# A change to a kernel

A Trainium2 kernel in raw Bass. Each change is traced through the code before it is run; then its result is given, and at the end why.

## The inputs

The reference program's inputs, by name, type and shape:

~~~text
x: float32 [100000, 64]
src: int32 [50000]
dst: int32 [50000]
edge_attr_32: float32 [50000, 32]
L1_gnn_W1n: float32 [64, 128]
L1_gnn_b1n: float32 [128]
L1_gnn_W2n: float32 [128, 64]
L1_gnn_b2n: float32 [64]
L1_gnn_W1e: float32 [32, 64]
L1_gnn_b1e: float32 [64]
L1_gnn_W2e: float32 [64, 64]
L1_gnn_b2e: float32 [64]
L1_gnn_res_w: float32 [1]
L1_gnn_dp_scale: float32 [1]
L1_gnn_gamma: float32 [64]
L1_gnn_beta: float32 [64]
~~~

## The kernel

This version passes the check below. Parts that the changes do not touch are left out, as marked.

~~~python
from contextlib import ExitStack
import concourse.bass as bass
from concourse import mybir
F32 = mybir.dt.float32
I32 = mybir.dt.int32
ALU = mybir.AluOpType
ACT = mybir.ActivationFunctionType
AX_X = mybir.AxisListType.X
P = 128
C = 64
CE = 32
N = 100000
E0 = 50000
T = 392
E = T * P
# ... lines 16 to 18 left out
G = 7
NG = T // G
GC = G * C
HALF = T // 2
ZROW = E
# ... lines 24 to 27 left out
TB = 98
NTB = T // TB
# ... lines 30 to 33 left out
class Phase:
    def __init__(self, nc, ctx):
        self.nc, self.ctx, self.sets, self.n, self.kept = nc, ctx, ([], []), -1, {}
        self.names, self.previous = {}, 0
# ... lines 38 to 41 left out
    def sem(self, name):
        if name not in self.names:
            pool, k = self.sets[self.n % 2], len(self.names)
            if k == len(pool):
                pool.append(self.ctx.enter_context(self.nc.semaphore(f"phase{self.n % 2}_{k}")))
            self.names[name] = pool[k]
        return self.names[name]
# ... lines 49 to 55 left out
class Landed:
    def __init__(self, sem):
        self.sem, self.at, self.end = sem, 0, 0
# ... lines 59 to 61 left out
def wait_apart(eng, passed, *waits):
    for sem, value in waits:
        eng.wait_ge(sem, value)
    eng.sem_inc(passed, 1)
class Chain:
    def __init__(self, eng, sem, base=0):
        self.eng, self.sem, self.base, self.n = eng, sem, base, 0
    def do(self, ins):
        ins.then_inc(self.sem, 1)
        self.n += 1
# ... lines 72 to 79 left out
def reused(i, b, n):
    return later(i) or b >= n
def bcast(ap, n):
    return ap.unsqueeze(2).to_broadcast([ap.shape[0], ap.shape[1], n])
def program(nc, x, src, dst, attr_t, w1n, b1n, w2n, b2n, w1e, b1e, w2e, b2e, res_w, dp_scale, gamma, beta, out):
    with ExitStack() as ctx:
        def sb(name, shape, dt=F32):
            return ctx.enter_context(nc.sbuf_tensor(name, shape, dt))
        def psum(name, shape):
            return ctx.enter_context(nc.psum_tensor(name, shape, F32))
        def dram(name, shape):
            return nc.dram_tensor(name, shape, F32).ap()
        ph = Phase(nc, ctx)
        keyrow = [dram(f"keyrow{a}", [E]) for a in range(2)]
        count = [dram(f"count{j}", [NP, 1]) for j in range(4)]
        node_tab = dram("node_tab", [NP, 8])
        e_feat = dram("e_feat", [E, C])
# ... lines 97 to 102 stand in the diff
        xd = dram("xd", [E, C])
        ident = sb("ident", [P, P])
        strict = sb("strict", [P, P])
        lower = sb("lower", [P, P])
        upper = sb("upper", [P, P])
        ones_row = sb("ones_row", [1, P])
        zeros = sb("zeros", [P, NC])
        res_col = sb("res_col", [P, 1])
# ... lines 111 to 115 left out
        after = sb("after", [P, 2, T])
        skey_col = sb("skey_col", [P, 2, T])
        rdeg = sb("rdeg", [P, 2, T])
        TS = T + 2 * G
        hop1_idx = sb("hop1_idx", [P, TS], I32)
        src_idx = sb("src_idx", [P, TS], I32)
# ... lines 122 to 137 stand in the diff
                a = a.bitcast(dt)
            if len(shape) == 2:
                a = a.rearrange("p (a b) -> p a b", a=shape[0])
            if len(shape) == 3:
                a = a.rearrange("p (a b c) -> p a b c", a=shape[0], b=shape[1])
            return a
        bank = [psum(f"bank{k}", [P, 512]) for k in range(8)]
        class Norm:
            def __init__(self, name, n):
                self.n = n
                self.s_var, self.s_root, self.s_shift, self.s_out = (
                    ph.sem(f"{name}_{what}") for what in ("var", "root", "shift", "out"))
                self.bs, self.m, self.d, self.r, self.b = take(n, 6), take(n), take(n), take(n), take(n)
            def stats(self, c, rows, k):
                if not isinstance(k, int) or k:
                    c.eng.wait_ge(self.s_out, k)
                for j in range(self.n):
                    ins = nc.vector.bn_stats(self.bs[:, j, :], rows[:, j, :])
# ... lines 156 to 176 left out
            def apply(self, act, rows, to, func, k, cols=None):
                cols = range(self.n) if cols is None else cols
                if cols[0] == 0:
                    act.wait_ge(self.s_shift, k + 1)
                for j in cols:
                    ins = nc.scalar.activation(to[:, j, :], rows[:, j, :], func, scale=self.r[:, j:j + 1],
                                               bias=self.b[:, j:j + 1])
                if cols[-1] == self.n - 1:
                    ins.then_inc(self.s_out, 1)
# ... lines 186 to 188 left out
        def keys():
            ph.next()
            s_in, s_conv, s_turn, s_col, s_row = (ph.sem(n) for n in ("k_in", "k_conv", "k_turn", "k_col", "k_row"))
            s_zero, s_clear, s_const, s_par = (ph.sem(n) for n in ("k_zero", "k_clear", "k_const", "k_par"))
# ... lines 193 to 195 left out
            with nc.Block() as block:
                @block.sync
                def _(sp):
                    ph.clear_previous(sp)
                    for a, arr in enumerate((src, dst)):
                        sp.dma_start(raw[:, a, :].rearrange("p (b e) -> p b e", b=NTB),
                                     arr.rearrange("(b p e) -> p b e", b=NTB, p=TB)).then_inc(s_in, 16)
                    sp.dma_start(res_col[:], res_w.unsqueeze(0).to_broadcast([P, 1])).then_inc(s_par, 16)
                    sp.dma_start(dp_col[:], dp_scale.unsqueeze(0).to_broadcast([P, 1])).then_inc(s_par, 16)
                    sp.dma_start(gamma_b[:], gamma.unsqueeze(0).to_broadcast([P, C])).then_inc(s_par, 16)
                    sp.dma_start(beta_b[:], beta.unsqueeze(0).to_broadcast([P, C])).then_inc(s_par, 16)
                    sp.wait_ge(s_zero, 1)
# ... lines 208 to 212 left out
                    for a in range(2):
                        sp.dma_start(keyrow[a].rearrange("(b p e) -> p b e", b=NTB, p=TB),
                                     rowf[:, a, :].rearrange("p (b e) -> p b e", b=NTB)).then_inc(s_row, 16)
# ... lines 216 to 219 left out
                def _(pool):
                    nc.gpsimd.memset(zeros[:], 0.0).then_inc(s_zero, 1)
# ... lines 222 to 234 left out
                def _(dve):
                    dve.wait_ge(s_in, 32)
                    for a in range(2):
                        nc.vector.tensor_copy(rowf[:, a, :], raw[:, a, :]).then_inc(s_conv, 1)
                    for a in range(2):
                        dve.wait_ge(s_turn, NTB * (a + 1))
                        nc.vector.tensor_copy(key[:, a, :], bank[a][:, 0:T]).then_inc(s_col, 1)
                    dve.wait_ge(s_col, 2)
                @block.tensor
                def _(pe):
                    pe.wait_ge(s_conv, 2)
                    pe.wait_ge(s_const, 9)
                    for a in range(2):
                        for b in range(NTB):
                            nc.tensor.transpose(bank[a][:, b * TB:(b + 1) * TB], rowf[:, a, b * P:(b + 1) * P],
                                                ident[0:TB, 0:TB]).then_inc(s_turn, 1)
        def ranks():
# ... lines 252 to 264 left out
            got = take(2, 4)
# ... lines 266 to 269 left out
            with nc.Block() as block:
                @block.sync
                def _(sp):
                    ph.clear_previous(sp)
                    def load(i, b):
                        if later(i):
                            sp.wait_ge(s_pair, i * 16 + 8 * b - 8)
                        for a in range(2):
                            for h in range(2):
                                sp.dma_start(kr[:, b, 2 * a + h, :],
                                             keyrow[a].rearrange("(h s e) -> h s e", h=2, e=P)
                                             [h, bass.ds(i * 2 + b, 1), :].to_broadcast([P, P])
                                             ).then_inc(s_row[b], 16)
# ... lines 283 to 317 left out
                def _(dve):
                    def pairs(s, uses, b, first):
# ... lines 320 to 357 left out
        def edge_mlp():
            ph.next()
            s_w, s_hid, s_z, s_act, s_mm, s_out = (ph.sem(n) for n in ("e_w", "e_hid", "e_z", "e_act", "e_mm", "e_out"))
            s_in = [ph.sem(f"e_in{b}") for b in range(2)]
# ... lines 362 to 366 left out
            b2 = take(C, parts=1)
# ... lines 368 to 372 left out
            with nc.Block() as block:
                @block.sync
                def _(sp):
# ... lines 376 to 380 left out
                    def load(i):
                        for b in range(2):
                            g = i * 2 + b
                            if later(i):
                                sp.wait_ge(s_z, g - 1)
                            sp.dma_start(at[b], attr_t[:, bass.ds(g * (G * P), G * P)]).then_inc(s_in[b], 16)
# ... lines 387 to 410 left out
                def _(act):
                    act.wait_ge(s_w, 64)
                    def bias(i):
                        for b in range(2):
# ... lines 415 to 417 left out
                            for h in range(2):
                                ins = nc.scalar.activation(z[b][:, h, :], bank[2 * b + h][0:C, 0:GC], ACT.Identity,
# ... lines 420 to 446 left out
        def offsets():
            ph.next()
            s_in, s_dve, s_pe, s_out = (ph.sem(n) for n in ("o_in", "o_dve", "o_pe", "o_out"))
# ... lines 450 to 454 left out
            with nc.Block() as block:
                @block.sync
                def _(sp):
                    ph.clear_previous(sp)
                    for j in range(4):
                        sp.dma_start(cnt[:, j, :], count[j].rearrange("(p c) o -> p (c o)", p=P)).then_inc(s_in, 16)
                    sp.wait_ge(s_dve, 18)
# ... lines 462 to 464 left out
                def _(pe):
                    pe.wait_ge(s_dve, 12)
# ... lines 467 to 469 left out
                def _(dve):
                    c = Chain(dve, s_dve)
                    dve.wait_ge(s_in, 64)
                    halves = cnt.rearrange("p (a h) c -> p a h c", a=2)
# ... lines 474 to 498 left out
        def records():
            ph.next()
            s_dve, s_stage, s_ready, s_fill = (ph.sem(n) for n in ("d_dve", "d_stage", "d_ready", "d_fill"))
# ... lines 502 to 507 left out
            got = [take(2, G, 8) for _ in range(2)]
# ... lines 509 to 513 left out
            with nc.Block() as block:
                @block.sync
                def _(sp):
                    ph.clear_previous(sp)
                    def load(i):
                        for b in range(2):
                            if later(i):
                                sp.wait_ge(put_out[b].sem, i * (16 * 2 * G))
                            sp.dma_start(drec[b][:, :, 8:DW], e_view[i * 2 + b]).then_inc(s_feat[b], 16)
                    turns(sp, NG // 2, load)
                @block.gpsimd
                def _(pool):
# ... lines 526 to 545 left out
                    for b in range(2):
                        pool.wait_ge(put_out[b].sem, 16 * 2 * G * (NG // 2))
                @block.vector
                def _(dve):
                    def stage(g, b):
                        nc.vector.tensor_scalar(gidx[b], key[:, :, bass.ds(g * G, G)], 1.0, None, ALU.mult).then_inc(s_stage, 1)
                    def group(i, b, half, n0, again):
                        c = Chain(dve, s_dve, n0)
                        g = i * 2 + b
                        cols = bass.ds(g * G, G)
# ... lines 556 to 560 left out
                        for a, rec in ((0, srec[b]), (1, drec[b])):
                            own = got[b][:, a, :, 3 * a:3 * a + 3]
# ... lines 563 to 586 left out
                            row = nc.vector.tensor_scalar(f[:, :, 3], f[:, :, 3], float(ZROW), None, ALU.add)
# ... lines 588 to 590 left out
                            else:
                                row.then_inc(s_ready, 1)
# ... lines 593 to 611 left out
                    with dve.Fori(mid, NG // 2 - 1) as i:
                        both(1, mid)(i)
                    for b in range(2):
                        i = NG // 2 - 1
                        n = group(i, b, 1, (i - mid) * 2 * per[1] + mid * 2 * per[0] + b * per[1], False)
# ... lines 617 to 629 stand in the diff
                    ph.clear_previous(sp)
                    for m, r in zip(meta, (s_rec, d_rec)):
                        sp.dma_start(m[:, :, 0:5], r[:, 0:5].rearrange("(t p) f -> p t f", p=P)).then_inc(s_in, 16)
                    sp.wait_ge(s_rows, 2 * NTB)
                    for a in range(2):
                        sp.dma_start(skey[a].rearrange("(b p e) -> p b e", b=NTB, p=TB),
                                     rows[:, a, :].rearrange("p (b e) -> p b e", b=NTB)).then_inc(s_put, 16)
# ... lines 637 to 645 stand in the diff
                    for a in range(2):
                        for b in range(NTB):
                            nc.tensor.transpose(bank[4 * a + b][0:TB, 0:P], skey_col[:, a, b * TB:(b + 1) * TB],
                                                ident[:]).then_inc(s_turn, 1)
                @block.vector
                def _(dve):
                    c = Chain(dve, s_dve)
# ... lines 653 to 659 stand in the diff
                        c.do(nc.vector.tensor_copy(end_idx[:, a, 0:T], meta[a][:, :, 3]))
                        c.do(nc.vector.tensor_copy(scat_idx[:, a, 0:T], meta[a][:, :, 4]))
                        for t in (end_idx[:, a, :], scat_idx[:, a, :], (hop1_idx, src_idx)[a][:, :]):
                            c.do(nc.vector.memset(t[:, T:TS], 0))
                    c.do(nc.vector.tensor_copy(dst_idx[:, 0:T], meta[1][:, :, 0]))
                    c.do(nc.vector.memset(dst_idx[:, T:TS], 0))
                    for a in range(2):
                        for b in range(NTB):
# ... lines 668 to 675 stand in the diff
                                    ).then_inc(s_sel, 1)
        def load_keys(sp, a, g, keys_all, sem):
            sp.dma_start(keys_all.rearrange("p k e -> p (k e)"),
# ... lines 679 to 716 stand in the diff
        assert NT * TURN == NG and NDC == 4 * NT and DCH % G == 0
        def hop(a, source, idx, norm=False, fresh=False, to_table=None, to_nodes=None, dense=None):
            ph.next()
            s_kr = [ph.sem(f"h_kr{b}") for b in range(2)]
            got_in = [ph.landed(f"got{b}", 16 * G * (NG // NB)) for b in range(NB)]
            s_st = [ph.sem(f"h_st{b}") for b in range(2)]
            put_out = [ph.landed(f"put{b}", 16 * G * (NG // 2) if to_nodes is not None else 0) for b in range(2)]
            s_dve, s_stage, s_sel, s_tab, s_acc, s_scat, s_sidx = (
# ... lines 725 to 727 left out
            cursor[0] = 0
            got = [take(G, C) for _ in range(NB)]
            gidx = [take(G, dt=I32) for _ in range(NB)]
            kr = [take(G, P) for _ in range(2)]
# ... lines 732 to 738 stand in the diff
                nln = Norm("nl", DCH)
                gb, bb = (t[:].unsqueeze(1).to_broadcast([P, DCH, C]) for t in (gamma_b, beta_b))
                _, _, v1, vo = node_chunks()
# ... lines 742 to 748 left out
            with nc.Block() as block:
                @block.sync
                def _(sp):
                    ph.clear_previous(sp)
                    def load(i, b, g):
# ... lines 754 to 759 stand in the diff
                            sp.dma_start(cur, v1[i + dense * NT]).then_inc(s_nin, 16)
                        if dense is not None and b == 2 and later(i):
                            sp.wait_ge(s_ndone, i)
                            sp.dma_start(vo[i + (dense * NT - 1)], res).then_inc(s_nout, 16)
                    groups(sp, load)
                    if dense is not None:
                        sp.wait_ge(s_ndone, NT)
                        sp.dma_start(vo[dense * NT + NT - 1], res).then_inc(s_nout, 16)
                        sp.wait_ge(s_nout, 16 * NT)
                @block.scalar
                def _(act):
                    if to_table is not None:
# ... lines 772 to 784 stand in the diff
                                s = b // 2
                                rows, to, func = ((cur, h, ACT.Relu), (h, h, ACT.Identity), (res, h, ACT.Relu),
                                                  (res, h, ACT.Relu))[s]
                                nln.apply(act, rows, to, func, i * 4 + s,
                                          range(k * (DCH // G), (k + 1) * (DCH // G)))
                            if k == 3 and reused(i, b, 1):
                                store(i, b, g)
# ... lines 792 to 797 stand in the diff
                            act.wait_ge(s_st[b], 16 * (NG // 2))
                @block.gpsimd
                def _(pool):
# ... lines 801 to 808 left out
                    def gather(i, b, g):
                        wait_apart(pool, passed, (s_stage, g + 1),
                                   *([sums.summed(g - (NB - 1))] if reused(i, b, NB) else []))
                        for k in range(G):
# ... lines 813 to 815 left out
                            ).then_inc(got_in[b % NB].sem, 16)
# ... lines 817 to 819 left out
                    if to_nodes is not None:
                        for b in range(2):
                            scatter(NG - 2 + b, b)
                        for b in range(2):
                            pool.wait_ge(put_out[b].sem, put_out[b].end)
                @block.tensor
                def _(pe):
# ... lines 827 to 839 stand in the diff
                    def stage(g, b):
                        nc.vector.tensor_scalar(gidx[b % NB], idx[:, bass.ds(g * G, G)], 1.0, None, ALU.mult
                                                ).then_inc(s_stage, 1)
# ... lines 843 to 862 stand in the diff
                                                    ).then_inc(s_scat, 1)
                    def finish_chunk(i):
                        nln.done(dve, i * 4 + 3)
                        nc.vector.scalar_tensor_tensor(res, h, 0.25, res, ALU.mult, ALU.add).then_inc(s_ndone, 1)
# ... lines 867 to 891 left out
                    def turn(i):
                        nd = Chain(dve, s_ndve, i * (4 + 4 * Norm.STEPS))
                        for b in range(TURN):
                            g = i * TURN + b
                            dve.wait_ge(s_kr[b % 2], uses(i, b, 2) * 16 + 16)
                            if reused(i, b, 2):
                                dve.wait_ge(*sums.summed(g - 1))
                            select(a, g, kr[b % 2], sel[b % 2], s_sel)
                            dve.wait_ge(got_in[b % NB].sem, uses(i, b, NB) * (16 * G) + (got_in[b % NB].at + 16 * G))
# ... lines 901 to 916 left out
                    sums.start(dve)
                    stage(0, 0)
                    stage(1, 1)
                    turns(dve, NT, turn)
                    post(NT - 1, TURN - 1, NG - 1)
# ... lines 922 to 928 stand in the diff
            ph.next()
            s_in = [ph.sem(f"n_in{b}") for b in range(2)]
            s_out = [ph.sem(f"n_out{b}") for b in range(2)]
            s_dve, s_done, s_add = (ph.sem(n) for n in ("n_dve", "n_done", "n_add"))
# ... lines 933 to 938 left out
            with nc.Block() as block:
                @block.sync
                def _(sp):
                    ph.clear_previous(sp)
                    def load(i):
                        for b in range(2):
                            if later(i):
                                sp.wait_ge(s_out[b], i * 16)
                            sp.dma_start(cur[b], vx[i * 2 + b]).then_inc(s_in[b], 16)
                            sp.dma_start(zz[b], vz[i * 2 + b]).then_inc(s_in[b], 16)
                    turns(sp, NDC // 2, load)
                @block.vector
                def _(dve):
                    def front(i, b):
                        c = Chain(dve, s_dve, i * (2 * Norm.STEPS) + b * Norm.STEPS)
                        dve.wait_ge(s_in[b], i * 32 + 32)
                        ln[b].stats(c, cur[b], i)
                        ln[b].shift(dve, i)
                    def back(i, b):
                        ln[b].done(dve, i)
                        nc.vector.tensor_tensor(h[b], h[b], zz[b], ALU.add).then_inc(s_add, 1)
# ... lines 960 to 990 left out
        def mlp_layer():
# ... lines 992 to 996 left out
            (s_w, s_dve, s_dve_out, s_fin, s_stage, s_sel, s_h, s_turn, s_ht, s_z, s_zb, s_hid, s_xt, s_msg, s_o, s_out,
             s_zero) = (ph.sem("m_" + n) for n in (
# ... lines 999 to 1001 left out
            w1, w2, b1, b2 = take(P, parts=C), take(C), take(1), take(C, parts=1)
# ... lines 1003 to 1005 left out
            msg = [take(G, C) for _ in range(2)]
# ... lines 1007 to 1010 left out
            flat = acc[:].rearrange("p t d -> p (t d)")
            def room(k, width):
                return flat[:, k * 2 * GC:(k + 1) * 2 * GC].rearrange("p (r d) -> p r d", d=width)
# ... lines 1014 to 1020 stand in the diff
            fview = d_rec.rearrange("(g k p) f -> g p k f", k=G, p=P)
            oview = xd.rearrange("(g k p) f -> g p k f", k=G, p=P)
            def slots(eng, body):
# ... lines 1024 to 1029 left out
            def age(i, b, n):
                return reused(i, b, n) if not isinstance(i, int) or i < NT else n > b
            with nc.Block() as block:
                @block.sync
                def _(sp):
                    ph.clear_previous(sp)
                    sp.dma_start(w1, w1n).then_inc(s_w, 16)
                    sp.dma_start(w2, w2n).then_inc(s_w, 16)
                    sp.dma_start(b1, b1n.unsqueeze(1)).then_inc(s_w, 16)
                    sp.dma_start(b2, b2n.unsqueeze(0)).then_inc(s_w, 16)
                    def load(i, b, g):
# ... lines 1041 to 1046 stand in the diff
                    def turn(i):
                        for b in range(TURN):
                            load(i, b, i * TURN + b)
                    turns(sp, NT, turn)
# ... lines 1051 to 1066 left out
                def _(pe):
                    pe.wait_ge(s_w, 64)
                    def first(i, b, g):
                        wait_apart(pe, ph.sem("passed_pe"), (s_h, g + 1), *([(s_ht, g)] if reused(i, b, 1) else []))
                        for k in range(G):
                            half = bank[k // 4][0:C, (k % 4) * P:(k % 4 + 1) * P]
                            mm = nc.tensor.transpose(half, h[b % 4][:, k, :], ident[:])
                        mm.then_inc(s_turn, 1)
                        pe.wait_ge(s_ht, g + 1)
                        if reused(i, b, 1):
                            pe.wait_ge(s_zb, g)
                        for r in range(2):
                            mm = nc.tensor.matmul(bank[2 + r][:, 0:GC], w1, ht[:, r, :], start=True, stop=True)
                        mm.then_inc(s_z, 1)
                    def second(i, b, g):
# ... lines 1082 to 1084 left out
                        for k in range(G):
                            t = xt[:, k * C:(k + 1) * C]
                            nc.tensor.matmul(t, hid[:, k * P:(k + 1) * P], w2, start=True, stop=False)
                            mm = nc.tensor.matmul(t, ones_row[:], b2, start=False, stop=True)
                        mm.then_inc(s_xt, 1)
# ... lines 1090 to 1098 stand in the diff
                        if age(i, b, 0):
                            first(i, b, g)
                        if age(i, b, 1):
                            add_up(i, b - 1, g - 1)
                    slots(pe, slot)
                @block.scalar
                def _(act):
                    act.wait_ge(s_w, 64)
# ... lines 1107 to 1113 stand in the diff
                        if reused(i, b, 1):
                            act.wait_ge(s_z, g)
                        fl = ht.rearrange("p r e -> p (r e)")
                        nc.scalar.activation(fl[:, 0:4 * P], bank[0][0:C, :], ACT.Copy)
                        nc.scalar.activation(fl[:, 4 * P:G * P], bank[1][0:C, 0:3 * P], ACT.Copy).then_inc(s_ht, 1)
                        act.wait_ge(s_z, g + 1)
                        if reused(i, b, 1):
                            act.wait_ge(s_hid, g)
                        for r in range(2):
                            ins = nc.scalar.activation(zb[:, r, :], bank[2 + r][:, 0:GC], ACT.Identity, bias=b1)
                        ins.then_inc(s_zb, 1)
# ... lines 1125 to 1137 stand in the diff
                        if age(i, b, 3):
                            act.wait_ge(s_out, g - 2)
                            act.dma_start(oview[g - 3], o[(b - 3) % 2]).then_inc(s_st[(b - 3) % 2], 16)
                    slots(act, slot)
                    for b in range(2):
                        act.wait_ge(s_st[b], 16 * (NG // 2))
                @block.vector
                def _(dve):
                    def stage(g, b):
                        cols = bass.ds(g * G, G)
                        nc.vector.tensor_scalar(gidx[b % 4][:, 0, :], src_idx[:, cols], 1.0, None, ALU.mult
                                                ).then_inc(s_zero, 1)
                        nc.vector.tensor_scalar(gidx[b % 4][:, 1, :], dst_idx[:, cols], 1.0, None, ALU.mult
                                                ).then_inc(s_stage, 1)
                    def first(i, b, g):
                        dve.wait_ge(s_kr[b % 2], i * (16 * TURN // 2) + (b // 2 * 16 + 16))
                        if reused(i, b, 4):
                            dve.wait_ge(*sums.summed(g - 3))
                        select(1, g, kr[b % 2], sel[b % 4], s_sel)
                        dve.wait_ge(got_in[b].sem, i * (32 * G) + (got_in[b].at + 32 * G))
                        ln_in.stats(Chain(dve, s_dve, g * Norm.STEPS), got[b], g)
                        stage(g + 2, b + 2)
                    def second(i, b, g):
# ... lines 1161 to 1164 left out
                        nc.vector.scalar_tensor_tensor(hid, zf, SLOPE, zf, ALU.mult, ALU.max).then_inc(s_hid, 1)
                    def messages(i, b, g):
                        dve.wait_ge(s_xt, g + 1)
                        dve.wait_ge(s_fe[b % 2], i * (16 * TURN // 2) + (b // 2 * 16 + 16))
                        nc.vector.tensor_tensor(msg[b % 2], xt[:, 0:GC].rearrange("p (k d) -> p k d", k=G), fe[b % 2],
                                                ALU.mult).then_inc(s_msg, 1)
                    def third(i, b, g):
# ... lines 1172 to 1181 stand in the diff
                        c = Chain(dve, s_fin, g * 2)
                        c.do(nc.vector.tensor_tensor(o[b % 2], o[b % 2], gb, ALU.mult))
                        c.wait()
                        c.do(nc.vector.tensor_tensor(o[b % 2], o[b % 2], bb, ALU.add))
# ... lines 1186 to 1207 left out
                    dve.wait_ge(s_out, NG)
        DG = 2 * G
        ND = T // DG
        def between(update, final):
            ph.next()
            s_in = [ph.sem(f"b_in{b}") for b in range(2)]
            s_dve, s_cols, s_h, s_done = (ph.sem("b_" + n) for n in ("dve", "cols", "h", "done"))
# ... lines 1215 to 1226 left out
            s_st = [p.sem if final else ph.sem(f"b_st{b}") for b, p in enumerate(put_out)]
# ... lines 1228 to 1233 left out
            with nc.Block() as block:
                @block.sync
                def _(sp):
                    ph.clear_previous(sp)
                    def load(i, b, g):
                        if later(i):
                            sp.wait_ge(s_st[b], i * stores + at[b])
                            sp.wait_ge(s_done, g - 1)
                        sp.dma_start(cur[b], vx[g]).then_inc(s_in[b], 16)
                    pair(sp, load)
                @block.vector
                def _(dve):
                    dve.wait_ge(s_cols, 1)
                    nc.vector.reciprocal(sqd, isq).then_inc(s_cols, 1)
                    nc.vector.tensor_scalar(qsq, isq, 0.25, None, ALU.mult).then_inc(s_cols, 1)
                    dve.wait_ge(s_cols, 3)
                    def front(i, b, g):
                        c = Chain(dve, s_dve, g * per)
                        cols = bass.ds(g * DG, DG)
                        dve.wait_ge(s_in[b], i * 16 + 16)
                        if update:
# ... lines 1255 to 1259 left out
                            if final:
                                c.do(nc.vector.tensor_scalar(sidx[b], scat_idx[:, 1, cols], 1.0, None, ALU.mult))
                                c.wait()
                                nc.vector.tensor_tensor(cur[b], cur[b], h[b], ALU.add).then_inc(s_done, 1)
# ... lines 1264 to 1269 left out
                    def back(i, b, g):
                        cols = bass.ds(g * DG, DG)
# ... lines 1272 to 1287 left out
                def _(act):
                    nc.scalar.activation(isq, rdeg[:, 1, :], ACT.Sqrt).then_inc(s_cols, 1)
# ... lines 1290 to 1335 left out
def kernel(x, src, dst, edge_attr_32, L1_gnn_W1n, L1_gnn_b1n, L1_gnn_W2n, L1_gnn_b2n, L1_gnn_W1e, L1_gnn_b1e,
# ... lines 1337 to 1343 left out
    arrays = {
# ... lines 1345 to 1352 left out
    arrays = {f"in_{n}": np.ascontiguousarray(a) for n, a in arrays.items()}
# ... lines 1354 to 1359 left out
~~~

## The check

Each version is built for the chip and then run in the instruction-level simulator with its race detector on. The run must end, and the outputs must be finite and agree with the reference within bounds. A version can fail by a data race, a semaphore race, a deadlock, NaN or inf, wrong values, a read of memory that it has not written, or a refusal by the build. The simulator fills memory that was never written with NaN and refuses most reads of bytes that still belong to an earlier tile. The race detector takes semaphore waits and drains, with what follows from them, as order. Queue order serves between TensorE's matmuls and transposes, except in the row-tile case below; on another engine it does not order a compute instruction's write after an earlier compute instruction's read, whatever the distance. It also counts as data races, when nothing orders them, two engines on one PSUM bank and 32-partition quadrant, reads included; two matmuls from different row tiles of one tiling mode into one bank and quadrant; and two Pool instructions in which different Q7 cores both read or both write the same 16 partitions, the cores being counted from each operand's start partition. A wait on an engine's compute instruction covers its earlier compute instructions. Most reads of SBUF or PSUM bytes last written under another tensor's name are refused, padding included.

## Change 1, to the kernel above

~~~diff
--- before.py
+++ after.py
@@ -97,6 +97,7 @@
         s_rec = dram("s_rec", [E, 8])
         d_rec = dram("d_rec", [E, DW])
         skey = [dram(f"skey{a}", [E]) for a in range(2)]
+        joins = [dram(f"joins{a}", [E]) for a in range(2)]
         table = [dram(f"table{a}", [TROWS, C]) for a in range(2)]
         z0 = dram("z0", [NP, C])
         x1 = dram("x1", [NP, C])
@@ -122,16 +123,15 @@
         dst_idx = sb("dst_idx", [P, TS], I32)
         end_idx = sb("end_idx", [P, 2, TS], I32)
         scat_idx = sb("scat_idx", [P, 2, TS], I32)
-        first_same = sb("first_same", [1, 2, T])
         acc = sb("acc", [P, T, C])
         WORK = 14600
         work = sb("work", [P, WORK])
         cursor = [0]
-        def take(*shape, dt=F32, parts=P):
+        def take(*shape, dt=F32, parts=P, first=0):
             n = 1
             for s in shape:
                 n *= s
-            a = work[0:parts, cursor[0]:cursor[0] + n]
+            a = work[first:parts, cursor[0]:cursor[0] + n]
             cursor[0] += n
             assert cursor[0] <= WORK, cursor[0]
             if dt != F32:
@@ -617,13 +617,14 @@
                         assert n == per[1], n
         def columns():
             ph.next()
-            s_in, s_dve, s_turn, s_rows, s_put, s_ft, s_z = (
-                ph.sem(n) for n in ("c_in", "c_dve", "c_turn", "c_rows", "c_put", "c_ft", "c_z"))
+            s_in, s_dve, s_turn, s_rows, s_put, s_ft, s_z, s_same = (
+                ph.sem(n) for n in ("c_in", "c_dve", "c_turn", "c_rows", "c_put", "c_ft", "c_z", "c_same"))
             cursor[0] = 0
             flat = acc[:].rearrange("p t d -> p (t d)")
             meta = [flat[:, a * T * 8:(a + 1) * T * 8].rearrange("p (t f) -> p t f", f=8) for a in range(2)]
             rows = take(2, NTB * P, parts=TB)
-            ends = take(2, 2, T, parts=1)
+            ends = take(2, NTB, parts=TB)
+            same = take(2, NTB * P, parts=TB)
             with nc.Block() as block:
                 @block.sync
                 def _(sp):
@@ -637,9 +638,16 @@
                     sp.wait_ge(s_put, 32)
                     sp.wait_ge(s_z, 1)
                     for a in range(2):
-                        v = skey[a].rearrange("(t e) -> e t", e=P)
-                        sp.dma_start(ends[:, 0, a, :], v[0:1, :], allow_slow_non_contiguous=True).then_inc(s_ft, 16)
-                        sp.dma_start(ends[:, 1, a, 1:T], v[P - 1:P, 0:T - 1], allow_slow_non_contiguous=True).then_inc(s_ft, 16)
+                        v = skey[a].rearrange("(t e) -> t e", e=P)
+                        for b in range(NTB):
+                            lo = 1 if b == 0 else 0
+                            sp.dma_start(ends[lo:TB, a, b:b + 1], v[b * TB + lo - 1:(b + 1) * TB - 1, P - 1:P],
+                                         allow_slow_non_contiguous=True).then_inc(s_ft, 16)
+                    sp.wait_ge(s_same, 2)
+                    for a in range(2):
+                        sp.dma_start(joins[a].rearrange("(b p e) -> p b e", b=NTB, p=TB),
+                                     same[:, a, :].rearrange("p (b e) -> p b e", b=NTB)).then_inc(s_put, 16)
+                    sp.wait_ge(s_put, 64)
                 @block.tensor
                 def _(pe):
                     pe.wait_ge(s_dve, 2)
@@ -653,7 +661,7 @@
                     dve.wait_ge(s_in, 32)
                     for a in range(2):
                         c.do(nc.vector.tensor_copy(skey_col[:, a, :], meta[a][:, :, 0]))
-                    nc.vector.memset(ends[:, 1, :, 0:1], -1.0).then_inc(s_z, 1)
+                    nc.vector.memset(ends, -1.0).then_inc(s_z, 1)
                     for a in range(2):
                         c.do(nc.vector.reciprocal(rdeg[:, a, :], meta[a][:, :, 1]))
                         c.do(nc.vector.tensor_copy((hop1_idx, src_idx)[a][:, 0:T], meta[a][:, :, 2]))
@@ -668,8 +676,11 @@
                             dve.wait_ge(s_turn, a * NTB + b + 1)
                             nc.vector.tensor_copy(rows[:, a, b * P:(b + 1) * P], bank[4 * a + b][0:TB, 0:P]
                                                   ).then_inc(s_rows, 1)
-                    dve.wait_ge(s_ft, 64)
-                    c.do(nc.vector.tensor_tensor(first_same[:], ends[:, 0, :, :], ends[:, 1, :, :], ALU.is_equal))
+                    dve.wait_ge(s_ft, 16 * 2 * NTB)
+                    for a in range(2):
+                        nc.vector.tensor_tensor(
+                            *(t[:, a, :].rearrange("p (b e) -> p b e", b=NTB) for t in (same, rows)),
+                            bcast(ends[:, a, :], P), ALU.is_equal).then_inc(s_same, 1)
                     c.wait()
         def select(a, g, kr, sel, s_sel):
             nc.vector.tensor_tensor(sel, kr, bcast(skey_col[:, a, bass.ds(g * G, G)], P), ALU.is_equal
@@ -679,38 +690,59 @@
                          skey[a].unsqueeze(0)[:, bass.ds(g * (G * P), G * P)].to_broadcast([P, G * P])
                          ).then_inc(sem, 16)
         class Sums:
-            def __init__(self, name, a, banks, carry_banks):
-                self.a, self.banks = a, [bank[k][:, 0:GC] for k in banks]
-                self.s_carry, self.s_in, self.s_fs, self.s_zero = (
-                    ph.sem(f"{name}_{what}") for what in ("carry", "handed", "first", "zero"))
-                self.out = [bank[k][0:1, 0:C] for k in carry_banks]
-                self.inn = [take(C, parts=1) for _ in range(2)]
-                self.fs = [take(G, parts=1) for _ in range(2)]
-            def summed(self, n):
-                return self.s_carry, n * G
+            TOP = P - 32
+            def __init__(self, name, a, pairs):
+                self.a, self.pairs = a, pairs
+                self.s_tile, self.s_in, self.s_zero = (ph.sem(f"{name}_{what}") for what in ("tile", "handed", "zero"))
+                self.s_join = [ph.sem(f"{name}_join{b}") for b in range(2)]
+                self.inn = [take(C, parts=P, first=self.TOP) for _ in range(2)]
+                start = cursor[0]
+                self.join = [take(G, P, parts=P, first=self.TOP) for _ in range(2)]
+                self.join_row = [work[P - 1:P, start + b * G * P:start + (b + 1) * G * P] for b in range(2)]
             def start(self, dve):
-                nc.vector.memset(self.inn[0], 0.0).then_inc(self.s_zero, 1)
-            def tile(self, pe, i, b, g, k, sel, row):
-                t = g * G + k
-                o = self.banks[b % len(self.banks)][:, k * C:(k + 1) * C]
-                carry, inn = self.out[(b + k) % 2], self.inn[(b + k) % 2]
-                nc.tensor.matmul(carry, sel[:, k, P - 1:P], row, start=True, stop=False)
-                nc.tensor.matmul(o, sel[:, k, :], row, start=True, stop=False)
-                if reused(i, b, 1) or k:
-                    pe.wait_ge(self.s_in, t)
-                else:
-                    pe.wait_ge(self.s_zero, 1)
-                nc.tensor.matmul(o, sel[0:1, k, :], inn, start=False, stop=True)
-                nc.tensor.matmul(carry, sel[0:1, k, P - 1:P], inn, start=False, stop=True).then_inc(self.s_carry, 1)
-            def first(self, act, b, g):
-                nc.scalar.activation(self.fs[b % 2], first_same[0:1, self.a, bass.ds(g * G, G)], ACT.Copy
-                                     ).then_inc(self.s_fs, 1)
-                act.wait_ge(self.s_fs, g + 1)
+                for t in self.join:
+                    nc.vector.memset(t, 0.0).then_inc(self.s_zero, 1)
+            def load(self, sp, i, b, g):
+                if reused(i, b, 2):
+                    sp.wait_ge(*self.summed(g - 1))
+                elif b == 0:
+                    sp.wait_ge(self.s_zero, 2)
+                sp.dma_start(self.join_row[b % 2], joins[self.a].unsqueeze(0)[:, bass.ds(g * (G * P), G * P)]
+                             ).then_inc(self.s_join[b % 2], 16)
+            def out(self, b, k):
+                two = self.pairs[b % len(self.pairs)]
+                return bank[two[k % 2]][:, (k // 2) * C:(k // 2 + 1) * C]
+            def halves(self, b, g, *arrays):
+                for c in range(2):
+                    n = (G + 1 - c) // 2
+                    ps = bank[self.pairs[b % len(self.pairs)][c]][:, 0:n * C].rearrange("p (k d) -> p k d", k=n)
+                    yield (ps, *arrays_of(arrays, g, c, n))
+            def add_up(self, pe, i, b, g, sel, rows):
+                pe.wait_ge(self.s_join[b % 2], i * (TURN // 2 * 16) + (b // 2 * 16 + 16))
+                for k in range(G):
+                    t, o = g * G + k, self.out(b, k)
+                    before = reused(i, b, 1) or k > 0
+                    if before and k == 0 and len(self.pairs) == 1:
+                        wait_apart(pe, ph.sem("passed_pe"), (self.s_in, t))
+                    ins = nc.tensor.matmul(o, sel[:, k, :], rows[:, k, :], start=True, stop=not before)
+                    if before:
+                        pe.wait_ge(self.s_in, t)
+                        ins = nc.tensor.matmul(o, self.join[b % 2][:, k, :], self.inn[(b + k + 1) % 2], start=False,
+                                               stop=True)
+                    ins.then_inc(self.s_tile, 1)
             def hand_on(self, act, i, b, g, k):
                 if reused(i, b, 1) or k:
-                    act.wait_ge(self.s_carry, g * G + k)
-                    nc.scalar.activation(self.inn[(b + k) % 2], self.out[(b + k + 1) % 2], ACT.Copy,
-                                         scale=self.fs[b % 2][:, k:k + 1]).then_inc(self.s_in, 1)
+                    act.wait_ge(self.s_tile, g * G + k)
+                    o = self.out(b, k - 1) if k else self.out(b - 1, G - 1)
+                    nc.scalar.activation(self.inn[(b + k + 1) % 2], o[self.TOP:P, :], ACT.Copy).then_inc(self.s_in, 1)
+            def summed(self, n):
+                return self.s_in, n * G
+        def arrays_of(arrays, g, c, n):
+            for t in arrays:
+                if g is None:
+                    yield t[:, c:G:2, ...]
+                else:
+                    yield t[:, bass.ds(g * G + c, n, 2), ...]
         NB = 4
         TURN = 8
         NT = NG // TURN
@@ -732,7 +764,7 @@
             sel = [take(G, P) for _ in range(2)]
             tb = [take(G, C) for _ in range(2)]
             sidx = [take(G, dt=I32) for _ in range(2)]
-            sums = Sums("h", a, range(NB), (4, 5))
+            sums = Sums("h", a, [(2 * b, 2 * b + 1) for b in range(NB)])
             ln = Norm("h", G) if norm else None
             if dense is not None:
                 cur, h, res = take(DCH, C), take(DCH, C), take(DCH, C)
@@ -754,6 +786,7 @@
                         if reused(i, b, 2):
                             sp.wait_ge(s_sel, g - 1)
                         load_keys(sp, a, g, kr[b % 2], s_kr[b % 2])
+                        sums.load(sp, i, b, g)
                         if dense is not None and b == 0:
                             if later(i):
                                 sp.wait_ge(s_nfree, i)
@@ -772,13 +805,12 @@
                         view = to_table[0:E, :].rearrange("(g k p) d -> g p k d", k=G, p=P)
                     def store(i, b, g):
                         if to_table is not None:
-                            act.wait_ge(s_tab, g)
+                            act.wait_ge(s_tab, g * 2)
                             act.dma_start(view[g - 1], tb[(b - 1) % 2]).then_inc(s_st[(b - 1) % 2], 16)
                     def group(i, b, g):
                         if norm:
                             ln.root(act, g)
                             ln.apply(act, got[b % NB], got[b % NB], ACT.Relu, g)
-                        sums.first(act, b, g)
                         for k in range(G):
                             sums.hand_on(act, i, b, g, k)
                             if dense is not None and b % 2:
@@ -792,6 +824,7 @@
                         if dense is not None and b % 2 == 0:
                             nln.root(act, i * 4 + b // 2)
                     groups(act, group)
+                    sums.hand_on(act, NT, 0, NG, 0)
                     store(NT, 0, NG)
                     if to_table is not None:
                         for b in range(2):
@@ -827,13 +860,12 @@
                     def sum_group(i, b, g):
                         pe.wait_ge(s_sel, g + 1)
                         if reused(i, b, NB):
-                            pe.wait_ge(s_acc, g - (NB - 1))
+                            pe.wait_ge(s_acc, g * 2 - 2 * (NB - 1))
                         if norm:
                             ln.done(pe, g)
                         else:
                             pe.wait_ge(got_in[b % NB].sem, uses(i, b, NB) * (16 * G) + (got_in[b % NB].at + 16 * G))
-                        for k in range(G):
-                            sums.tile(pe, i, b, g, k, sel[b % 2], got[b % NB][:, k, :])
+                        sums.add_up(pe, i, b, g, sel[b % 2], got[b % NB])
                     groups(pe, sum_group)
                 @block.vector
                 def _(dve):
@@ -843,20 +875,21 @@
                     def post(i, b, g):
                         b2, cols = b % 2, bass.ds(g * G, G)
                         dve.wait_ge(*sums.summed(g + 1))
-                        ps = sums.banks[b % NB].rearrange("p (k d) -> p k d", k=G)
                         if to_table is not None:
                             if reused(i, b, 2):
                                 dve.wait_ge(s_st[b2], uses(i, b, 2) * 16)
-                            nc.vector.tensor_tensor(tb[b2], ps, bcast(rdeg[:, a, cols], C), ALU.mult
-                                                    ).then_inc(s_tab, 1)
-                        if fresh:
-                            nc.vector.tensor_scalar(acc[:, cols, :], ps, 1.0, None, ALU.mult).then_inc(s_acc, 1)
-                        else:
-                            nc.vector.tensor_tensor(acc[:, cols, :], acc[:, cols, :], ps, ALU.add).then_inc(s_acc, 1)
+                            for c, (ps, rd) in enumerate(sums.halves(b, g, rdeg[:, a, :])):
+                                nc.vector.tensor_tensor(tb[b2][:, c:G:2, :], ps, bcast(rd, C), ALU.mult
+                                                        ).then_inc(s_tab, 1)
+                        for ps, ac in sums.halves(b, g, acc):
+                            if fresh:
+                                nc.vector.tensor_scalar(ac, ps, 1.0, None, ALU.mult).then_inc(s_acc, 1)
+                            else:
+                                nc.vector.tensor_tensor(ac, ac, ps, ALU.add).then_inc(s_acc, 1)
                         if to_nodes is not None:
                             if reused(i, b, 2):
                                 dve.wait_ge(put_out[b2].sem, uses(i, b, 2) * (16 * G) + put_out[b2].at)
-                            dve.wait_ge(s_acc, g + 1)
+                            dve.wait_ge(s_acc, g * 2 + 2)
                             nc.vector.tensor_scalar(sidx[b2], scat_idx[:, a, cols], 1.0, None, ALU.mult
                                                     ).then_inc(s_sidx, 1)
                             nc.vector.tensor_tensor(tb[b2], acc[:, cols, :], bcast(rdeg[:, a, cols], C), ALU.mult
@@ -922,7 +955,7 @@
                     if dense is not None:
                         finish_chunk(NT - 1)
                         dve.wait_ge(s_ndone, NT)
-                    dve.wait_ge(s_acc, NG)
+                    dve.wait_ge(s_acc, 2 * NG)
         def node_chunks():
             return [t.rearrange("(p j c) d -> j p c d", p=P, c=DCH) for t in (x, z0, x1, out)]
         def nodes_after_first():
@@ -1014,7 +1047,7 @@
             got = [room(k, C) for k in range(TURN)]
             h = [room(TURN + k, C) for k in range(4)]
             sel = [room(TURN + 4 + k, P) for k in range(4)]
-            sums = Sums("m", 1, (5,), (6, 7))
+            sums = Sums("m", 1, [(5, 6)])
             ln_in, ln_out = Norm("mi", 2 * G), Norm("mo", G)
             xt = bank[4]
             gb, bb = (t[:].unsqueeze(1).to_broadcast([P, G, C]) for t in (gamma_b, beta_b))
@@ -1041,6 +1074,7 @@
                         if reused(i, b, 2):
                             sp.wait_ge(s_sel, g - 1)
                         load_keys(sp, 1, g, kr[b % 2], s_kr[b % 2])
+                        sums.load(sp, i, b, g)
                         if reused(i, b, 2):
                             sp.wait_ge(s_msg, g - 1)
                         sp.dma_start(fe[b % 2], fview[g][:, :, 8:DW]).then_inc(s_fe[b % 2], 16)
@@ -1090,9 +1124,8 @@
                     def add_up(i, b, g):
                         pe.wait_ge(s_msg, g + 1)
                         if reused(i, b, 1):
-                            pe.wait_ge(s_o, g)
-                        for k in range(G):
-                            sums.tile(pe, i, b, g, k, sel[b % 4], msg[b % 2][:, k, :])
+                            pe.wait_ge(s_o, g * 2)
+                        sums.add_up(pe, i, b, g, sel[b % 4], msg[b % 2])
                     def slot(i, b, g):
                         if age(i, b, 1):
                             second(i, b - 1, g - 1)
@@ -1107,7 +1140,7 @@
                     def first(i, b, g):
                         ln_in.root(act, g)
                         if reused(i, b, 4):
-                            act.wait_ge(s_o, g - 3)
+                            act.wait_ge(s_o, g * 2 - 6)
                         ln_in.apply(act, got[b % TURN], h[b % 4], ACT.Relu, g, range(G)).then_inc(s_h, 1)
                         ln_in.apply(act, got[b % TURN], h[b % 4], ACT.Relu, g, range(G, 2 * G))
                         act.wait_ge(s_turn, g + 1)
@@ -1125,13 +1158,13 @@
                     def slot(i, b, g):
                         if age(i, b, 0):
                             first(i, b, g)
-                        if age(i, b, 1):
-                            sums.first(act, b - 1, g - 1)
                         for k in range(G):
-                            if age(i, b, 1):
+                            if age(i, b, 1) and k:
                                 sums.hand_on(act, i, b - 1, g - 1, k)
                             if k == 2 and age(i, b, 2):
                                 ln_out.root(act, g - 2)
+                            if k == G - 1 and age(i, b, 1):
+                                sums.hand_on(act, i, b - 1, g - 1, G)
                             if k >= 3 and age(i, b, 2):
                                 ln_out.apply(act, o[b % 2], o[b % 2], ACT.Identity, g - 2,
                                              range(2 * (k - 3), min(2 * (k - 2), G)))
@@ -1172,10 +1205,9 @@
                         if reused(i, b, 2):
                             dve.wait_ge(s_st[b % 2], i * (16 * TURN // 2) + b // 2 * 16)
                         dve.wait_ge(*sums.summed(g + 1))
-                        nc.vector.scalar_tensor_tensor(o[b % 2], sums.banks[0].rearrange("p (k d) -> p k d", k=G),
-                                                       res_col[:], h[b % 4][:, G:2 * G, :], ALU.mult, ALU.add
-                                                       ).then_inc(s_o, 1)
-                        dve.wait_ge(s_o, g + 1)
+                        for ps, to, own in sums.halves(b, None, o[b % 2], h[b % 4][:, G:2 * G, :]):
+                            nc.vector.scalar_tensor_tensor(to, ps, res_col[:], own, ALU.mult, ALU.add).then_inc(s_o, 1)
+                        dve.wait_ge(s_o, g * 2 + 2)
                         ln_out.stats(Chain(dve, s_dve_out, g * Norm.STEPS), o[b % 2], g)
                     def finish(i, b, g):
                         ln_out.done(dve, g)
~~~

### Trace

1. Hunks in order.
- DRAM `joins[a]` [E] is added and SBUF `first_same` goes. `take` gains `first`.
- `columns`: `ends` becomes [98,2,4], `same` [98,2,512], semaphore `s_same`; 8 small loads, a compare, 2 stores.
- `Sums`: bank pairs, `inn` and `join` on partitions 96..127, semaphores `s_tile`, `s_in`, `s_zero`, `s_join[2]`.
- `hop`: pairs (0,1),(2,3),(4,5),(6,7); `s_tab` and `s_acc` counted by two; a last `hand_on`.
- `mlp_layer`: pair (5,6); `s_o` by two; `hand_on(..., G)` at `k == G - 1`.

2. `ends`: is each element written before the compare? NTB = 392/98 = 4. `memset(ends, -1.0)` raises `s_z`, and SP waits for 1. For b=0, lo=1: `v[0:97]` goes to `ends[1:98]`, 97 rows each. For b=3: `v[293:391]` goes to rows 0..97. Element (p,b) thus holds the last key of tile b*98+p-1, and (0,0) keeps -1. The source `skey` follows `sp.wait_ge(s_put, 32)`. Loads: 8, hence 128 = `16 * 2 * NTB`. Agreed.

3. The compare reads `rows`, which DVE itself wrote. SP waited `s_rows` for 8 before its stores and these loads, so DVE's wait on `s_ft` carries that order. Shapes are [98,4,128] on all three operands, all from partition 0. SP stores after `s_same` 2, and waits `s_put` 64. The index (b*98+p)*128+e is tile-major, as `Sums.load` reads it.

4. Join operand. `join` is [96:128, 7, 128]; `join_row[b]` starts at start+b*896 on partition 127, the same slots. DVE zeroes both, each raising `s_zero`; SP at b=0 of the first turn waits for 2, and b=1 follows on that queue. PE waits `s_join`, so it never reads unwritten rows. Rows 96..126 are zero times finite sums, and row 127 carries the last output row when the keys match.

5. Join reuse: group g overwrites group g-2. `summed(g - 1)` is `s_in` at (g-1)*7; hand-on number n waits `s_tile` n, so tiles through group g-2 are complete. PE's threshold: i=0, b=0 gives 16, b=7 gives 64; a slot with b=-1, i=1 gives 64+(-16+16)=64 on `s_join[1]`, exactly four loads. No second load is in flight on one semaphore.

6. Is the `inn` parity right? Tile k reads `inn[(b+k+1)%2]` and `hand_on` writes the same index. With k=6, then k=0 of b+1, the parity alternates. In the MLP, k=G gives (b+8)%2 = b%2, and the next group's tile 0 reads (b+2)%2 = b%2. Overwriting waits on `s_tile` t, past the reader t-2.

7. PSUM collisions. Tile k's main matmul goes to bank k%2 while ACT reads bank (k-1)%2. Tile k+1 returns to the latter only after `pe.wait_ge(self.s_in, t)`. At the group edge in `hop`, k=6 and the next k=0 lie in different pairs. In the MLP both are bank 5, closed by `wait_apart(... (self.s_in, t))` and by `s_o` at 2g. DVE's `post(g)` waits `s_in` (g+1)*7, which is after ACT's read of the final tile; PE re-enters that pair at g+4 after `s_acc` 2g+2. No pair meets.

8. Row tiles: the join is K=32 at row 96, the main is K=128, a different tiling mode. In `mlp_layer`, `ones_row` at row 0 writes bank 4, never 5 or 6. The first-matmul flag, by the Trainium skill's PSUM page, clears bits over the whole bank but not data; earlier columns in that bank are finished groups, and nothing else writes the bank between a main and its join. Accumulation holds.

9. Halves: c=0 takes 0,2,4,6 (n=4), c=1 takes 1,3,5 (n=3); columns 0:256 and 0:192 fit a bank. One PSUM input per DVE instruction. For g=55, c=0 the slice starts at 385 and its last index is 391, inside 392, although start + n*step is 393; how the builder bounds a stepped slice is not shown.

10. Counts: `store` of g-1 waits `s_tab` 2g; the scatter path waits `s_acc` 2g+2; MLP `first` waits 2g-6, meaning group g-4 finished; the end waits 2*NG. All match two increments per group.

11. Space: dense `hop`, taking DCH = 28 (NP's line is left out): 1792+28+1792+1792+896+14 = 6314 words, sums 1920, three chunks 5376, node norm 280: 13890 words, 55560 bytes of 58400. The unseen lines could add; the printed takes fit.

12. Deadlock in `hop`? `summed(g)` used to be raised by PE and is now raised by ACT's `hand_on` k=0 of group g, behind `ln.root(act, g)` and `ln.apply(..., g)`. DVE's `post(g-1)` waits for it. If, inside `turn`, the post stands before this group's `ln.shift`, ACT waits on DVE and DVE on ACT. Those lines (901 to 916) are left out, so their order is unsettled. Without `norm` no such link exists. SP's `load(g)` waits on `hand_on(g-1, 0)`, whose inputs were loaded one group earlier. The final `hand_on(NT, 0, NG, 0)` reads `out(-1, 6)`, pair 3, the pair of group 55, and feeds the last `post`.

13. MLP deadlock: `third(g)` waits `hand_on(g, G)`, issued at k=6 of slot g+1, directly behind `hand_on(g, 6)`, on which the old carry also depended. The applies at k=3..5 already stood in front. No new cycle.

14. Weighing: no printed line yields a race, unwritten read or wrong sum. The riskiest new access is ACT's read of `o[self.TOP:P, :]` beside PE's writes, closed by alternating banks and `pe.wait_ge(self.s_in, t)`. The remaining danger is the unseen place of `post` against `ln.shift`, a deadlock if unfavourable. The forecast is a pass.

Verdict before the run: it passes the check (chance of passing: 69 in 100).

### Result

The version passed the check.

## Why change 1 passed

A near version failed with a data race:

~~~text
PsumBankConflict: PSUM bank conflict (core 0): Activation READ(bank0) and the earlier DVE READ(bank0) both use PSUM bank 0, partitions 96-127, and nothing orders them: the earlier instruction is DVE instruction #4810 and engine Activation is only synchronized with DVE instructions through #4807.
Prior Instruction I-3942 : DVE TensorScalarPtr out=[dt.float32@acc_set:[[25088, 128], [128, 4], [1, 64]]] in=[dt.float32@bank0_set:[[512, 128], [1, 256]], 1] op0=AluOpType.mult reverse0=False op1=AluOpType.bypass reverse1=False apply_transpose=False is_tensor_scalar_addr=False is_scalar_tensor_tensor=False is_tensor_tensor_scan=False negate_second_output=False  update:S[phase0_8]++1
[cut]
~~~

From that version to this one:

~~~diff
--- before.py
+++ after.py
@@ -737,5 +737,5 @@
                     nc.scalar.activation(self.inn[(b + k + 1) % 2], o[self.TOP:P, :], ACT.Copy).then_inc(self.s_in, 1)
             def summed(self, n):
-                return self.s_tile, n * G
+                return self.s_in, n * G
         def arrays_of(arrays, g, c, n):
             for t in arrays:
@@ -825,4 +825,5 @@
                             nln.root(act, i * 4 + b // 2)
                     groups(act, group)
+                    sums.hand_on(act, NT, 0, NG, 0)
                     store(NT, 0, NG)
                     if to_table is not None:
@@ -1159,8 +1160,10 @@
                             first(i, b, g)
                         for k in range(G):
-                            if age(i, b, 1):
+                            if age(i, b, 1) and k:
                                 sums.hand_on(act, i, b - 1, g - 1, k)
                             if k == 2 and age(i, b, 2):
                                 ln_out.root(act, g - 2)
+                            if k == G - 1 and age(i, b, 1):
+                                sums.hand_on(act, i, b - 1, g - 1, G)
                             if k >= 3 and age(i, b, 2):
                                 ln_out.apply(act, o[b % 2], o[b % 2], ACT.Identity, g - 2,
~~~

The easiest place to break is the end of a group. `hand_on` with k=0 of the next group has Activation read `o[self.TOP:P, :]` of tile 6, which lies in the even bank of the pair. `post` has DVE read that same bank through `halves`.

In the near version `summed` returned `self.s_tile, n * G`. DVE's wait for `s_tile` (g+1)*7 and Activation's wait in `hand_on` for the same value were met by the same matmul, so neither reader waited for the other. The message shows it: Activation READ(bank0) against a DVE `TensorScalarPtr` of 256 columns of bank 0 into `acc`, partitions 96-127. This is the c=0 half in pair (0,1); the Activation instruction is not printed, so likely that `hand_on`.

Now `return self.s_in, n * G` holds DVE until hand-on number (g+1)*7 has finished reading. The last group needs a hand-on with no successor: `sums.hand_on(act, NT, 0, NG, 0)` in `hop`, and k = `G` in `mlp_layer`, where the hand-on of a group's tile 6 also moves one slot earlier on Activation.

The deciding rule, two engines on one bank and quadrant, reads included, comes from the check and the message; the Trainium skill's PSUM page measures read against read as a hardware error. Chip behaviour of this version: not run.

The trace in hindsight. The forecast was right. Step 12's "Without `norm` no such link exists" does not speak of `dense`: there `nln.apply`, which waits on `s_shift`, stands before later hand-ons on Activation, but behind `hand_on` k=0 of its own group, so `post(g-1)` on DVE does not depend on it and only a later `post` does. Step 7 decided it: "after ACT's read of the final tile" is exactly the order that the near version lacked. Hand-on (g+1)*7 reads tile (g+1)*7-1, and PE re-enters the pair at g+4 after `s_acc` 2g+2; both recount. Step 14 ranked Activation beside PE as the riskiest access, though the near run broke on Activation beside DVE. Step 12 left `post` against `ln.shift` open on left-out lines; the pass settles that no deadlock occurs there. Step 9's 393 against 392 is settled too: the build accepts the slice. Step 11 rested on an assumed `DCH` of 28; the build found room.

To carry over. When a change adds a second engine's read of a PSUM bank, check that one of the two readers of that bank and quadrant is ordered, directly or through another engine, after the other read's own completion, not only after the matmul that releases both, and that the last group's increment is still issued.
